# A change to a kernel

A Trainium2 kernel in raw Bass. Each change is traced through the code before it is run; then its result is given, and at the end why.

## The inputs

The reference program's inputs, by name, type and shape:

~~~text
L0_attn_x: float32 [2, 1024, 128]
L0_attn_time_maa_x: float32 [128]
L0_attn_time_maa: float32 [4, 1, 1, 128]
L0_attn_maa_w1: float32 [128, 128]
L0_attn_maa_w2: float32 [4, 32, 128]
L0_attn_decay_w1: float32 [64, 128]
L0_attn_decay_w2: float32 [64, 128]
L0_attn_aaa_w1: float32 [16, 128]
L0_attn_aaa_w2: float32 [16, 128]
L0_attn_kkk_w1: float32 [16, 128]
L0_attn_kkk_w2: float32 [16, 128]
L0_attn_gate_w1: float32 [128, 128]
L0_attn_gate_w2: float32 [128, 128]
L0_attn_ma_w1: float32 [16, 128]
L0_attn_ma_w2: float32 [16, 128]
L0_attn_mk_w1: float32 [16, 128]
L0_attn_mk_w2: float32 [16, 128]
L0_attn_time_decay: float32 [128]
L0_attn_time_faaaa: float32 [128]
L0_attn_time_aaaaa: float32 [128]
L0_attn_time_misc_a: float32 [128]
L0_attn_time_misc_k: float32 [128]
L0_attn_Wr: float32 [128, 128]
L0_attn_Wk: float32 [128, 128]
L0_attn_Wv: float32 [128, 128]
L0_attn_Wo: float32 [128, 128]
L0_attn_ln_w: float32 [128]
L0_attn_ln_b: float32 [128]
L0_ffn_Wqkv: float32 [6, 128, 3072]
L0_ffn_q_scale: float32 [6, 64]
L0_ffn_k_scale: float32 [6, 64]
L0_ffn_Wo: float32 [6, 1024, 128]
L0_ffn_ln_g: float32 [6, 128]
L0_ffn_ln_b: float32 [6, 128]
L0_ffn_W1: float32 [6, 128, 682]
L0_ffn_b1: float32 [6, 682]
L0_ffn_W2: float32 [6, 341, 128]
L0_ffn_b2: float32 [6, 128]
~~~

## The kernel

This version passes the check below. Parts that the changes do not touch are left out, as marked.

~~~python
from collections import namedtuple
from contextlib import ExitStack
import numpy as np
import concourse.bass as bass
from concourse import mybir
from concourse.bass import ds
F32 = mybir.dt.float32
BF16 = mybir.dt.bfloat16
ALU = mybir.AluOpType
ACT = mybir.ActivationFunctionType
AX = mybir.AxisListType.X
P = 128
B, T, C = 2, 1024, 128
N = B * T
HEADS, HS = 16, 8
GROUP = 512
GROUPS = N // GROUP
CHUNK = 32
CHUNKS = N // CHUNK
SEQ_CHUNKS = T // CHUNK
Y_EPS, NORM_FLOOR, LN_EPS = 0.00064, 1e-12, 1e-5
DEPTH, DH, WINDOW = 6, 64, 32
AH = 16
INNER = AH * DH
PAIRS = AH // 2
FF = int(C * 4 * 2 / 3)
FF_PARTS = [(at, min(P, FF - at)) for at in range(0, FF, P)]
BLOCKS = N // P
SEQ_BLOCKS = T // P
# ... lines 30 to 33 left out
class Signal:
    def __init__(self, signals, name, per=1, credit=0):
        self.sem, self.per, self.credit = signals.semaphore(name), per, credit
    def after(self, turn, part=None):
        return (turn + self.credit) * self.per + (self.per if part is None else part)
class PhaseSignals(ExitStack):
# ... lines 40 to 42 left out
    def semaphore(self, name):
# ... lines 44 to 46 left out
        sem = self.semaphore(name)
# ... lines 48 to 65 left out
V_MAAX, V_MAA, V_DECAY, V_AAAAA, V_MISCA, V_MISCK, V_FAAAA, V_LNW, V_LNB, V_ONE, V_YEPS, V_LNEPS, V_FLOOR, V_NFLOOR, V_NAAAAA = \
# ... lines 67 to 70 left out
def build_projections(nc, a, t, loads, banks, v_dram, v_rep, xx, mix):
    with PhaseSignals(nc) as sems, ExitStack() as ctx:
        def sig(name, **kw):
            return Signal(sems, name, **kw)
# ... lines 75 to 87 left out
        xm_made = [sig(f"xm_made{g}") for g in range(4)]
# ... lines 89 to 117 left out
        def cols(tile, j):
# ... lines 119 to 226 left out
        def _(act):
# ... lines 228 to 239 left out
            for name, j in order:
                if name in ("a", "g2"):
                    act.wait_ge(done[name].sem, j + 1)
                if name == "a":
# ... lines 244 to 246 left out
                    nc.scalar.activation(unheld[:, g_of[j]], bank("a", j)[:, :], ACT.Sigmoid, scale=-1.0,
                                         bias=vecs[:, V_NAAAAA:V_NAAAAA + 1]).then_inc(a_made.sem, 1)
# ... lines 249 to 260 left out
                for out, (r0, r1), func, column in outs:
                    bias = 0.0 if column is None else vecs[r0:r1, column:column + 1]
                    nc.scalar.activation(out[r0:r1, cols(out, j)], bank(name, j)[r0:r1, :], func, bias=bias).then_inc(made.sem, 1)
def build_steps(nc, a, sems, ctx, t, banks, v_dram, v_rep, state, y, zy, x_mid, x):
    def sig(name, **kw):
        return Signal(sems, name, **kw)
    def sb(name, shape):
        return ctx.enter_context(nc.sbuf_tensor(name, shape, F32))
    W = HS * CHUNKS
    RATE = float(np.exp(-0.5))
# ... lines 271 to 295 left out
    EIGHT, QUAD, HEADS_IN = 8, 32, 4
# ... lines 297 to 316 left out
        sig(n) for n in ("stat_made", "mv_made", "ln_log", "ln_made", "normed", "mid_turned", "x_copied"))
    U_BANKS, Y_BANKS, S_BANKS = (banks[0], banks[1]), (banks[2], banks[3]), (banks[4], banks[5])
# ... lines 319 to 321 left out
    O_BANKS = CHAIN_BANKS
    PART_BANKS, CENTRE_BANKS, VAR_BANKS = (banks[7], banks[4], banks[0], banks[5]), (banks[2], banks[0]), (banks[3], banks[7])
# ... lines 324 to 349 left out
    def sync(sp):
        for j in range(1, GROUPS):
            if j >= 2:
                sp.wait_ge(vk_added.sem, STEPS * (j - 1))
            for h in range(HEADS):
                part = slice(HS * h, HS * (h + 1))
# ... lines 356 to 361 left out
    def scalar(act):
# ... lines 363 to 387 left out
        def decays(j):
            nc.scalar.activation(decay[:, CHUNKS + GROUP * j:CHUNKS + GROUP * (j + 1)], t["w"][:, g_of[j]], ACT.Exp,
                                 scale=-RATE).then_inc(decay_made.sem, 1)
# ... lines 391 to 420 left out
        def shift_bonus(j):
            act.wait_ge(bonus_made.sem, GROUPS)
            out = bonus[:, g_of[j]]
            nc.scalar.activation(out, out, ACT.Identity, bias=vecs[:, V_LNB:V_LNB + 1]).then_inc(bonus_shifted.sem, 1)
# ... lines 425 to 427 left out
        def inverse_y(j):
            act.wait_ge(var_product.sem, place(j) + 1)
            nc.scalar.activation(ysq[:, g_of[j]], VAR_BANKS[place(j) % 2][:, :], ACT.Ln, scale=1.0 / HS,
                                 bias=vecs[:, V_YEPS:V_YEPS + 1]).then_inc(y_log.sem, 1)
            act.wait_ge(y_log.sem, place(j) + 1)
            nc.scalar.activation(ysq[:, g_of[j]], ysq[:, g_of[j]], ACT.Exp, scale=-0.5).then_inc(y_recip.sem, 1)
        def inverse_ln(j):
            var = ln_mv[:, PER * j:PER * (j + 1), 1]
            act.wait_ge(mv_made.sem, PER * (place(j) + 1))
            nc.scalar.activation(var, var, ACT.Ln, bias=vecs[:, V_LNEPS:V_LNEPS + 1]).then_inc(ln_log.sem, 1)
            act.wait_ge(ln_log.sem, place(j) + 1)
            nc.scalar.activation(var, var, ACT.Exp, scale=-0.5).then_inc(ln_made.sem, 1)
        def copy_x(j):
# ... lines 441 to 443 left out
            for part, at in ((slice(0, 64), t0), (slice(64, P), t0 + 1)):
                nc.scalar.activation(x[part, s, at:at + GROUP], CENTRE_BANKS[place(j) % 2][part, :], ACT.Copy).then_inc(x_copied.sem, 1)
# ... lines 446 to 485 left out
    def vector(dve):
        nc.vector.memset(decay[:, 0:CHUNKS], 1.0).then_inc(edged.sem, 1)
        nc.vector.tensor_scalar(bonus_ones[:, :], t["headones"][:, :], vecs[:, V_FAAAA:V_FAAAA + 1], None, ALU.mult).then_inc(constants_made.sem, 1)
        nc.vector.scalar_tensor_tensor(out=head_centring[:, :], in0=t["headones"][:, :], scalar=-1.0 / HS, in1=t["ident"][:, :],
                                       op0=ALU.mult, op1=ALU.add).then_inc(constants_made.sem, 1)
        nc.vector.tensor_copy(rows(S_BANKS[1][:, :]), t["rowmask"][:, :].unsqueeze(2).to_broadcast([P, HS, CHUNKS])).then_inc(s_set.sem, 1)
        def soft_sum(j):
            dve.wait_ge(z_log.sem, j + 1)
            dve.wait_ge(z_relu.sem, j + 1)
            nc.vector.tensor_tensor(Z_BANK[:, :], Z_BANK[:, :], relu_z[:, :], ALU.add).then_inc(soft.sem, 1)
        def soft_gate(j):
            dve.wait_ge(soft.sem, soft.after(j, 1))
            nc.vector.scalar_tensor_tensor(out=Z_BANK[:, :], in0=Z_BANK[:, :], scalar=0.5, in1=t["mk"][:, g_of[j]],
                                           op0=ALU.add, op1=ALU.mult).then_inc(soft.sem, 1)
        def soft_growth(j):
            dve.wait_ge(soft.sem, soft.after(j, 2))
            nc.vector.scalar_tensor_tensor(out=Z_BANK[:, :], in0=t["w"][:, g_of[j]], scalar=RATE, in1=Z_BANK[:, :],
                                           op0=ALU.mult, op1=ALU.subtract).then_inc(soft.sem, 1)
        def unit_kk(j):
            dve.wait_ge(kk_norm.sem, j + 1)
            nc.vector.tensor_tensor(KK_BANK[:, :], KK_BANK[:, :], t["kkraw"][:, g_of[j]], ALU.mult).then_inc(kk_unit.sem, 1)
        def gated_kk(j):
# ... lines 508 to 510 left out
            nc.vector.tensor_tensor(ka[:, :], KK_BANK[:, :], t["a"][:, g_of[j]], ALU.mult).then_inc(kk_gated.sem, 1)
        def steps_a(j):
# ... lines 513 to 516 left out
            nc.vector.tensor_tensor(a_step[:, g_of[j]], KK_BANK[:, :], decay[:, g_of[j]], ALU.mult).then_inc(a_made.sem, 1)
        def steps_k(j):
            dve.wait_ge(gain_made.sem, j + 1)
            nc.vector.tensor_tensor(k_step[:, g_of[j]], Z_BANK[:, :], t["k"][:, g_of[j]], ALU.mult).then_inc(k_made.sem, 1)
        def steps_b(j):
            dve.wait_ge(growth_made.sem, j + 1)
            dve.wait_ge(kk_gated.sem, j + 1)
            nc.vector.scalar_tensor_tensor(out=b_step[:, g_of[j]], in0=Z_BANK[:, :], scalar=-1.0, in1=ka[:, :],
                                           op0=ALU.mult, op1=ALU.mult).then_inc(b_made.sem, 1)
        def steps_r(j):
            dve.wait_ge(decay_again.sem, j + 1)
            nc.vector.tensor_tensor(r_step[:, g_of[j]], Z_BANK[:, :], t["r"][:, g_of[j]], ALU.mult).then_inc(r_made.sem, 1)
        def times_a(p, l):
# ... lines 530 to 536 left out
            nc.vector.tensor_tensor(rows(m[:, p, :]), rows(S_BANKS[p][:, :]), step(a_step, l), ALU.mult).then_inc(s_a[p].sem, 1)
        def times_b(p, l):
            dve.wait_ge(u_product[p].sem, l + p)
            dve.wait_ge(b_made.sem, l // STEPS + 1)
            nc.vector.tensor_tensor(rows(ub[:, p, :]), rows(U_BANKS[p][:, :]), step(b_step, l), ALU.mult).then_inc(ub_made[p].sem, 1)
        def renew0(l):
            if l:
                dve.wait_ge(vk_added.sem, l + 1)
                dve.wait_ge(s_copied.sem, l)
                nc.vector.tensor_tensor(S_BANKS[0][:, :], S_BANKS[0][:, :], ubvk[:, :], ALU.add).then_inc(s_new[0].sem, 1)
# ... lines 547 to 549 left out
        def renew1(l):
            dve.wait_ge(ub_made[1].sem, l + 1)
            nc.vector.tensor_tensor(S_BANKS[1][:, :], S_BANKS[1][:, :], ub[:, 1, :], ALU.add).then_inc(s_new[1].sem, 1)
        def times_r(l):
# ... lines 554 to 557 left out
            nc.vector.tensor_tensor(m2[:, l % 2, :, 1, :], rows(S_BANKS[1][:, :]), step(r_step, l), ALU.mult).then_inc(s_r[1].sem, 1)
# ... lines 559 to 570 left out
        def end_g():
            dve.wait_ge(s_new[1].sem, CHUNK)
            dve.wait_ge(ub_made[0].sem, CHUNK - 1)
            nc.vector.tensor_tensor(rows(G_BANK[:, :]), rows(S_BANKS[1][:, :]), last, ALU.mult).then_inc(g_set.sem, 1)
        def spread_g_first(s):
# ... lines 576 to 579 left out
            nc.vector.tensor_tensor(by_heads(spread[:, cs, :]), in_heads(g, EIGHT), head_mask(EIGHT), ALU.mult).then_inc(g_spread_first.sem, 1)
# ... lines 581 to 588 left out
        def end_h():
            dve.wait_ge(s_copied.sem, CHUNK)
            dve.wait_ge(s_new[0].sem, CHUNK)
            nc.vector.tensor_tensor(rows(state[:, 0, :]), rows(S_BANKS[0][:, :]), last, ALU.mult).then_inc(ended.sem, 1)
# ... lines 593 to 615 left out
        def next_start(n):
            for s in range(B):
# ... lines 618 to 621 left out
                nc.vector.tensor_tensor(start[:, c + 1, :], CHAIN_BANKS[s][:, 0:HS], H[:, c, :], ALU.add).then_inc(started.sem, 1)
        def whole_y(j):
            dve.wait_ge(y_part.sem, place(j) + 1)
            nc.vector.tensor_tensor(y[:, g_of[j]], PART_BANKS[j][:, :], y[:, g_of[j]], ALU.add).then_inc(y_full.sem, 1)
        def unit_y(j):
            dve.wait_ge(y_recip.sem, place(j) + 1)
            nc.vector.scalar_tensor_tensor(out=yc[:, g_of[j]], in0=CENTRE_BANKS[place(j) % 2][:, :], scalar=vecs[:, V_LNW:V_LNW + 1],
                                           in1=ysq[:, g_of[j]], op0=ALU.mult, op1=ALU.mult).then_inc(y_unit.sem, 1)
        def gate_y(j):
# ... lines 631 to 633 left out
            nc.vector.tensor_tensor(y_j, y_j, bonus[:, g_of[j]], ALU.add).then_inc(y_biased.sem, 1)
            dve.wait_ge(y_biased.sem, place(j) + 1)
            nc.vector.tensor_tensor(y_j, y_j, t["g"][:, g_of[j]], ALU.mult).then_inc(y_gated.sem, 1)
        def add_x(j):
# ... lines 638 to 640 left out
            nc.vector.tensor_tensor(x_j, O_BANKS[place(j) % 2][:, :].rearrange("p (n c) -> p n c", c=C), x_j, ALU.add).then_inc(summed.sem, 1)
# ... lines 642 to 647 left out
        def norm_x(j):
            dve.wait_ge(ln_made.sem, place(j) + 1)
            for n in range(PER * j, PER * (j + 1)):
                nc.vector.tensor_scalar(x_mid[:, n, :], x_tok[:, n, :], ln_mv[:, n, 0:1], ln_mv[:, n, 1:2],
                                        ALU.subtract, ALU.mult).then_inc(normed.sem, 1)
# ... lines 653 to 681 left out
    def gpsimd(pool):
        def times_k(l):
# ... lines 684 to 687 left out
            nc.gpsimd.tensor_tensor(out=vk_of(l), in0=vk_of(l), in1=step(k_step, l), op=ALU.mult).then_inc(vk_made.sem, 1)
        def add_vk(l):
# ... lines 690 to 693 left out
            nc.gpsimd.tensor_tensor(out=rows(ubvk[:, :]), in0=rows(ub[:, 0, :]), in1=vk_of(l), op=ALU.add).then_inc(vk_added.sem, 1)
        def times_r(l):
# ... lines 696 to 699 left out
            nc.gpsimd.tensor_tensor(out=m2[:, l % 2, :, 0, :], in0=rows(s_copy[:, l % 2, :]), in1=step(r_step, l), op=ALU.mult).then_inc(s_r[0].sem, 1)
        def r_times_k(j):
            pool.wait_ge(r_made.sem, j + 1)
            nc.gpsimd.tensor_tensor(out=rk[:, g_of[j]], in0=r_step[:, g_of[j]], in1=k_step[:, g_of[j]], op=ALU.mult).then_inc(rk_made.sem, 1)
# ... lines 704 to 716 left out
        def spread_g(e, s):
# ... lines 718 to 720 left out
            nc.gpsimd.tensor_tensor(out=by_heads(spread[:, cs, :]), in0=in_heads(g, EIGHT), in1=head_mask(EIGHT), op=ALU.mult).then_inc(g_spread.sem, 1)
        def spread_start(c0, c1):
# ... lines 723 to 725 left out
            for s in range(B):
# ... lines 727 to 729 left out
                nc.gpsimd.tensor_tensor(out=by_heads(spread[:, cs, :]), in0=in_heads(start[:, cs, :], c1 - c0), in1=head_mask(c1 - c0),
                                        op=ALU.mult).then_inc(start_spread.sem, 1)
        def make_bonus(j):
            pool.wait_ge(rk_read.sem, j + 1)
            pool.wait_ge(ub_made[1].sem, CHUNK)
            nc.gpsimd.tensor_tensor(out=by_token(bonus, j), in0=by_step(rk[:, g_of[j]]), in1=by_step(t["v"][:, g_of[j]]),
                                    op=ALU.mult).then_inc(bonus_made.sem, 1)
# ... lines 737 to 748 left out
    def tensor(pe):
# ... lines 750 to 790 left out
        def last_y(i):
# ... lines 792 to 795 left out
            mm = nc.tensor.matmul(Y_BANKS[(CHUNK - 1) % 2][:, 0:2 * CHUNKS], t["collect"][:, P * i:P * (i + 1)],
                                  m2[:, (CHUNK - 1) % 2, i, :, :].rearrange("p s c -> p (s c)"), start=(i == 0), stop=(i == HS - 1))
            if i == HS - 1:
                mm.then_inc(y_product.sem, 1)
        def quads(out, left, right, cols):
            for q in range(P // QUAD):
                part = slice(QUAD * q, QUAD * (q + 1))
                mm = nc.tensor.matmul(out[part, cols], left[part], right[part], start=True, stop=True, skip_group_check=True)
            return mm
        def chain(n):
            for s in range(B):
# ... lines 807 to 815 left out
                quads(CHAIN_BANKS[s], prop[:, c, :], start[:, c, :], slice(0, HS)).then_inc(chain_product.sem, 1)
        def part_of_starts(c0, c1):
            for n in range(c0, c1):
                for s in range(B):
# ... lines 820 to 827 left out
                    mm = quads(PART_BANKS[j], spread[:, SEQ_CHUNKS * s + n, :], zy[:, s, CHUNK * n:CHUNK * (n + 1)], slice(at, at + CHUNK))
                    if n % (SEQ_CHUNKS // 2) == SEQ_CHUNKS // 2 - 1:
                        mm.then_inc(y_part.sem, 1)
# ... lines 831 to 842 left out
        def project(j):
# ... lines 844 to 848 left out
            for i, n in enumerate(range(PER * j, PER * (j + 1))):
                mm = nc.tensor.matmul(O_BANKS[place(j) % 2][:, C * i:C * (i + 1)], yc[:, P * n:P * (n + 1)], t["w_o"][:, :], start=True, stop=True)
            mm.then_inc(o_product.sem, 1)
        def turn_x(j):
# ... lines 853 to 855 left out
            for i, n in enumerate(range(PER * j, PER * (j + 1))):
# ... lines 857 to 895 left out
PAIR = 2
BLOCK_PAIRS = BLOCKS // PAIR
PT = PAIR * P
RING = WINDOW + PAIR * P
V_SLOTS = 4
QUARTERS = PAIRS // 2
LAYER_WIDTHS = (("wqkv", 3 * INNER), ("wo", INNER), ("w1", 2 * FF), ("w2", len(FF_PARTS) * C), ("qk_gain", 4 * DH))
def build_stream(nc, a, sems, ctx, banks, x, x_mid, early, mixed, out):
    def sb(name, shape, dt=F32):
        return ctx.enter_context(nc.sbuf_tensor(name, list(shape), dt))
    def sig(name, per=1, credit=2):
        return Signal(sems, name, per, credit)
    def two(name, shape):
        return [sb(f"{name}{u}", shape) for u in range(2)]
    ident, masks_f, spread_f, norm_gb, eps, b1, b2, tables, spread16, mask16, centring, mean_ones, floor, minus_floor = (
        early[n] for n in ("ident", "mask_f", "spread_f", "norm_gb", "eps", "b1", "b2", "tables", "spread16", "mask16", "centring", "mean_ones",
                           "floor", "minus_floor"))
    xf = sb("xf", (P, N))
    wqkv, wo, w1, w2, qk_gain = ((early[name], sb(f"{name}_1", (P, width))) for name, width in LAYER_WIDTHS)
    gains, v_tok = two("gains", (P, 4, DH)), [sb(f"v_tok{u}", (P, INNER)) for u in range(V_SLOTS)]
    squares = sb("squares", (P, 2 * INNER))
    rot = sb("rot", (P, 3, 2 * INNER))
    turned, qk, rnorm = rot[:, 1, :], (rot[:, 0, :], rot[:, 2, :]), two("rnorm", (P, 2 * AH))
    q_T, k_T = sb("q_T", (P, PAIRS, P)), sb("k_T", (P, PAIRS, RING))
    v_shift = two("v_shift", (P, INNER))
    probs, p_T = two("probs", (P, PAIRS, 2, DH)), two("p_T", (P, 2, AH, WINDOW))
    p_blocks = sb("p_blocks", (P, 2, AH, WINDOW))
# ... lines 923 to 929 stand in the diff
    LAYER_LOADS = 5
    w_loaded = sig("w_loaded", per=16 * LAYER_LOADS, credit=0)
    cleared = sig("cleared", credit=0)
    CLEARED = 2
    cleared_early = sig("cleared_early", credit=0)
    CLEARED_EARLY = 3
    x_ready = sig("x_ready", per=2, credit=BLOCK_PAIRS)
    gains_made = sig("gains_made")
    qk_product, v_product, squared = sig("qk_product", per=4), sig("st_v_product", per=2), sig("squared", per=4)
    rotated, rot_added, ss_made, above_floor = sig("rotated", per=4), sig("rot_added", per=4), sig("ss_made", per=2), sig("above_floor")
    rnorm_log, rnorm_made, qk_made, v_read = sig("rnorm_log"), sig("rnorm_made"), sig("qk_made", per=2), sig("v_read", per=2)
    v_placed, p_placed = sig("v_placed", per=2 * 16), sig("p_placed", per=2 * WINDOWS * 16)
    q_turned, qT_made, k_turned, kT_made, halo_made = sig("q_turned", per=2), sig("qT_made", per=2), sig("k_turned", per=2), sig("kT_made", per=2), sig("halo_made")
    s_product, peak_made, shifted, exp_made = sig("s_product"), sig("peak_made", per=2), sig("shifted", per=2), sig("exp_made")
    total_made, p_normed, p_turned = sig("total_made", per=2), sig("p_normed"), sig("p_turned")
# ... lines 945 to 951 stand in the diff
    QK_BANKS = Q_BANKS + K_BANKS
    S_BANKS, T_BANKS = (banks[4], banks[5]), (banks[6], banks[7])
    LAST = STREAM - 1
    LAST_PAIR = LAST // PAIR
    LAST_S_BANKS, BESIDE_FF_BANK, FINAL_BANKS = (banks[0], banks[1]), banks[2], S_BANKS
    FINAL_PARTS = ((0, 4), (4, 8), (8, 12), (12, 14), (14, 16))
    final_stats, final_mv = sb("fi_stats", (P, BLOCKS, 6)), sb("fi_mv", (P, BLOCKS, 2))
    f_turned, f_added, f_counted, f_gathered, f_log, f_inverted, f_normed, f_stored = (
        sig(n, credit=0) for n in ("fi_turned", "fi_added", "fi_counted", "fi_gathered", "fi_log", "fi_inverted", "fi_normed", "fi_stored"))
# ... lines 961 to 964 left out
    def ff_bank(m):
        return BESIDE_FF_BANK if m == LAST_PAIR - 1 else FF_BANK
    def layer_cols(tile, n, width, at=0, size=None):
        return tile[(n // BLOCKS) % 2][:, at:at + (width if size is None else size)]
# ... lines 969 to 973 left out
    def halves(buf, m):
        s, t0 = (PAIR * m % BLOCKS) // SEQ_BLOCKS, P * (PAIR * m % SEQ_BLOCKS)
        return [(slice(0, 64), buf[0:64, s, t0:t0 + PT]), (slice(64, P), buf[64:P, s, t0 + 1:t0 + 1 + PT])]
    def ring_at(n):
        return WINDOW + P * (n % 2)
    def stream(turn):
        for n in range(STREAM):
# ... lines 981 to 983 left out
            def pair(lag, stage, *which):
                if 0 <= n - lag < STREAM and (n - lag) % PAIR == PAIR - 1:
                    stage((n - lag) // PAIR, *which)
            turn(at, pair)
    def load_layer(sp, layer, slot):
        for tile, name, width in ((wqkv, "wqkv", 3 * INNER), (wo, "wo", INNER), (w1, "w1", 2 * FF), (w2, "w2", len(FF_PARTS) * C)):
            sp.dma_start(tile[slot][:, :], a[name][ds(layer, 1), :, :].rearrange("l p n -> p (l n)")).then_inc(w_loaded.sem, 16)
        sp.dma_start(qk_gain[slot][:, :], a["qk_gain"][ds(layer, 1), :].to_broadcast([P, 4 * DH])).then_inc(w_loaded.sem, 16)
    def load_early(sp):
        for tile, name in ((ident, "ident"), (masks_f, "mask"), (spread_f, "mask_spread"), (norm_gb, "norm_gb"), (eps, "eps"), (b1, "b1"), (b2, "b2")):
            sp.dma_start(tile[:, :], a[name]).then_inc(const_loaded.sem, 16)
        for h in range(2):
            part = slice(SEQ_BLOCKS // 2 * h, SEQ_BLOCKS // 2 * (h + 1))
            sp.dma_start(tables[:, part, :], a["tables"][:, part, :]).then_inc(const_loaded.sem, 16)
        load_layer(sp, 0, 0)
    def sync(sp):
# ... lines 1000 to 1006 left out
        def place_p(n):
            sp.wait_ge(p_turned.sem, p_turned.after(n))
            sp.wait_ge(o_product.sem, o_product.after(n - 2))
            sp.wait_ge(p_placed.sem, p_placed.after(n - 1))
            for w in range(WINDOWS):
                for half in range(2):
                    row = DH * (w // 2) + WINDOW * half
                    sp.dma_start(p_T[n % 2][row:row + WINDOW, w % 2, :, :], p_blocks[WINDOW * w:WINDOW * (w + 1), half, :, :]).then_inc(p_placed.sem, 16)
# ... lines 1015 to 1019 left out
        for s in (v_placed, p_placed):
            sp.sem_inc(s.sem, s.credit * s.per)
# ... lines 1022 to 1026 left out
        for layer in range(1, DEPTH - 1):
            for n in range(EARLY):
                place(layer * BLOCKS + n)
            sp.wait_ge(x_ready.sem, x_ready.after(layer * BLOCK_PAIRS - 1))
            sp.wait_ge(w_loaded.sem, w_loaded.after(layer))
            load_layer(sp, layer + 1, (layer + 1) % 2)
            for n in range(EARLY, BLOCKS):
                place(layer * BLOCKS + n)
        for n in range(BLOCKS - 1):
            place((DEPTH - 1) * BLOCKS + n)
# ... lines 1037 to 1047 left out
    def gpsimd(pool):
        for s in (gains_made, rot_added, qk_made, halo_made, p_normed):
            pool.sem_inc(s.sem, s.credit * s.per)
# ... lines 1051 to 1056 left out
        def table_gains(n):
            pool.wait_ge(w_loaded.sem, w_loaded.after(n // BLOCKS))
            pool.wait_ge(rotated.sem, rotated.after(n - 2))
            nc.gpsimd.tensor_tensor(out=gains[n % 2][:, :, :].rearrange("p f d -> p (f d)"),
                                    in0=tables[:, ds(n % SEQ_BLOCKS, 1), :].rearrange("p n c -> p (n c)"),
                                    in1=layer_cols(qk_gain, n, 4 * DH), op=ALU.mult).then_inc(gains_made.sem, 1)
        def add_turned(n, i):
            part = slice(INNER * i, INNER * (i + 1))
            pool.wait_ge(rotated.sem, rotated.after(n, 2 * (i + 1)))
            half = DH // 2
            for f in range(2):
                to, frm = slice(half * f, half * (f + 1)), slice(half * (1 - f), half * (2 - f))
                out = by_head(qk[n % 2][:, part])[:, :, to]
                nc.gpsimd.tensor_tensor(out=out, in0=out, in1=by_head(turned[:, part])[:, :, frm], op=ALU.add).then_inc(rot_added.sem, 1)
        def unit(n, i):
            u, half = n % 2, slice(INNER * i, INNER * (i + 1))
            pool.wait_ge(rnorm_made.sem, rnorm_made.after(n))
            pool.wait_ge(rot_added.sem, rot_added.after(n, 2 * (i + 1)))
            nc.gpsimd.tensor_tensor(out=by_head(qk[u][:, half]), in0=by_head(qk[u][:, half]),
                                    in1=rnorm[u][:, AH * i:AH * (i + 1)].unsqueeze(2).to_broadcast([P, AH, DH]),
                                    op=ALU.mult).then_inc(qk_made.sem, 1)
# ... lines 1078 to 1085 left out
        def unit_probs(n):
            u = n % 2
            pr = probs[u][:, :, :, :].rearrange("p a b d -> p (a b) d")
            pool.wait_ge(total_made.sem, total_made.after(n))
            nc.gpsimd.tensor_tensor(out=pr, in0=pr, in1=total[u][:, :].unsqueeze(2).to_broadcast([P, AH, DH]),
                                    op=ALU.mult).then_inc(p_normed.sem, 1)
        def turn(at, pair):
# ... lines 1093 to 1105 left out
    def tensor(pe):
        for s in (qk_product, v_product, q_turned, k_turned, s_product, o_product, y_product, cent_product,
                  var_product, gate_product, a_product, y2_product):
            pe.sem_inc(s.sem, s.credit * s.per)
# ... lines 1110 to 1112 left out
        def project_qk(n, i):
            if i == 0:
                pe.wait_ge(x_ready.sem, x_ready.after(n // PAIR - BLOCK_PAIRS))
                pe.wait_ge(w_loaded.sem, w_loaded.after(n // BLOCKS))
                pe.wait_ge(rotated.sem, rotated.after(n - 1))
# ... lines 1118 to 1121 left out
            if i == 3:
                pe.wait_ge(rotated.sem, rotated.after(n, 1))
            nc.tensor.matmul(QK_BANKS[i][:, :], shifted_tokens(x, n, P), layer_cols(wqkv, n, 3 * INNER, 512 * i, 512),
                             start=True, stop=True).then_inc(qk_product.sem, 1)
        def project_v(n, i):
            pe.wait_ge(rotated.sem, rotated.after(n, 2 + i))
            nc.tensor.matmul(V_BANKS[i][:, :], shifted_tokens(x, n, P), layer_cols(wqkv, n, 3 * INNER, 2 * INNER + 512 * i, 512),
                             start=True, stop=True).then_inc(v_product.sem, 1)
        def transposes(outs, turned, source, read, n):
            for i in range(PAIRS):
                if i % 4 == 0:
                    pe.wait_ge(read.sem, read.after(n, i // 4 + 1))
                mm = nc.tensor.transpose(outs[i // 4][:, P * (i % 4):P * (i % 4 + 1)], source[:, P * i:P * (i + 1)], ident[:, :])
                if i % 4 == 3:
                    mm.then_inc(turned.sem, 1)
        def turn_q(n):
            pe.wait_ge(qk_made.sem, qk_made.after(n, 1))
            if n == LAST:
                pe.wait_ge(rotated.sem, rotated.after(n))
# ... lines 1141 to 1146 left out
        def masks(n):
            mask = mask16[:, ds(0 if n % SEQ_BLOCKS == 0 else 1, 1), :]
            for p in range(2):
                rows = slice(DH * p, DH * (p + 1))
# ... lines 1151 to 1153 left out
        def scores(n, q):
# ... lines 1155 to 1157 left out
            for a_ in (2 * q, 2 * q + 1):
                for w in range(WINDOWS):
                    for p in range(2):
                        at, rows = WINDOW * w, slice(DH * p, DH * (p + 1))
                        keys = ring_at(n) - WINDOW + at
                        mm = nc.tensor.matmul(s_banks(n)[p][at:at + WINDOW, 2 * WINDOW * a_:2 * WINDOW * (a_ + 1)],
                                              q_T[rows, a_, at:at + WINDOW], k_T[rows, a_, keys:keys + 2 * WINDOW],
                                              start=False, stop=True, skip_group_check=True)
            if q == QUARTERS - 1:
                mm.then_inc(s_product.sem, 1)
        def outputs(n, q):
            if q == 0:
                if n < LAST - 1:
                    pe.wait_ge(shifted.sem, shifted.after(n + 1))
                elif n == LAST - 1:
                    pe.wait_ge(kT_made.sem, kT_made.after(LAST))
                else:
                    pe.wait_ge(shifted.sem, shifted.after(n))
                pe.wait_ge(v_read.sem, v_read.after(n))
                pe.wait_ge(v_placed.sem, v_placed.after(n))
                pe.wait_ge(p_placed.sem, p_placed.after(n))
            for a_ in (2 * q, 2 * q + 1):
                for turn_ in range(2):
                    v = v_tok[n % V_SLOTS] if turn_ else v_shift[n % 2]
                    for g in range(2):
                        for p in range(2):
                            rows, head = slice(DH * g, DH * (g + 1)), 2 * a_ + p
                            at = DH * a_ + WINDOW * turn_
                            mm = nc.tensor.matmul(o_banks(n)[g][DH * p:DH * (p + 1), at:at + WINDOW], v[rows, DH * head:DH * (head + 1)],
# ... lines 1187 to 1192 stand in the diff
                pe.wait_ge(oT_made.sem, oT_made.after(n + 1))
                if m == LAST_PAIR - 1:
                    pe.wait_ge(v_read.sem, v_read.after(LAST))
                elif m == LAST_PAIR:
# ... lines 1197 to 1202 stand in the diff
            if h == 1:
                mm.then_inc(y_product.sem, 1)
        def centres(m):
            pe.wait_ge(xm_made.sem, xm_made.after(m))
            nc.tensor.matmul(ff_bank(m)[:, 0:PT], centring[:, :], shifted_tokens(xm, PAIR * m, PT), start=True, stop=True).then_inc(cent_product.sem, 1)
        def variances(m):
            pe.wait_ge(cent_squared.sem, cent_squared.after(m))
            nc.tensor.matmul(ff_bank(m)[:, PT:2 * PT], mean_ones[:, :], cent_sq[:, :], start=True, stop=True).then_inc(var_product.sem, 1)
        def up(m, parts, at, made):
            for j, i in enumerate(parts):
                f0, size = FF_PARTS[i]
                mm = nc.tensor.matmul(ff_bank(m)[0:size, PT * j:PT * (j + 1)], layer_cols(w1, PAIR * m, 2 * FF, at + f0, size), xn_T[:, :],
                                      start=True, stop=True)
            mm.then_inc(made.sem, 1)
        def up_gate_full(m):
            pe.wait_ge(xnT_made.sem, xnT_made.after(m))
            up(m, (0, 1), FF, gate_product)
        def up_gate_tail(m):
            pe.wait_ge(gate_made.sem, gate_made.after(m, 2))
            up(m, (2,), FF, gate_product)
        def up_a_full(m):
            pe.wait_ge(gate_made.sem, gate_made.after(m))
            up(m, (0, 1), 0, a_product)
        def up_a_tail(m):
            pe.wait_ge(ff_made.sem, ff_made.after(m, 2))
            up(m, (2,), 0, a_product)
        def down(m):
            pe.wait_ge(ff_made.sem, ff_made.after(m))
            for i, (_, size) in enumerate(FF_PARTS):
                w = layer_cols(w2, PAIR * m, len(FF_PARTS) * C, C * i, C)
                mm = nc.tensor.matmul(ff_bank(m)[:, 0:PT], w[0:size], ff_T[0:size, i, :], start=(i == 0), stop=(i == len(FF_PARTS) - 1))
            mm.then_inc(y2_product.sem, 1)
        def turn(at, pair):
            at(1, project_v, 1)
            at(2, turn_k)
            pair(6, up_gate_tail)
            at(2, turn_q)
            at(0, project_qk, 0)
            pair(6, up_a_full)
            pair(5, variances)
            at(0, project_qk, 1)
            pair(6, up_a_tail)
# ... lines 1245 to 1250 left out
            pair(5, up_gate_full)
            pair(6, down)
            at(0, project_qk, 3)
            at(0, project_v, 0)
            pair(4, project_o, 0)
            pair(4, project_o, 1)
# ... lines 1257 to 1260 left out
            pair(4, centres)
        stream(turn)
        def final_turn(part):
            n0, n1 = FINAL_PARTS[part]
            pe.wait_ge(oT_made.sem, oT_made.after(LAST - 1))
            if part >= 2:
                pe.wait_ge(f_added.sem, part - 1)
            pe.wait_ge(x_ready.sem, x_ready.after((DEPTH - 1) * BLOCK_PAIRS + n1 // PAIR - 1))
            for n in range(n0, n1):
                mm = nc.tensor.transpose(FINAL_BANKS[part % 2][:, C * (n - n0):C * (n - n0 + 1)], xf[:, P * n:P * (n + 1)], ident[:, :])
            mm.then_inc(f_turned.sem, 1)
# ... lines 1272 to 1305 left out
        variances(m)
        up_a_tail(m - 1)
        final_turn(2)
        down(m - 1)
        up_gate_full(m)
        up_gate_tail(m)
        up_a_full(m)
        final_turn(3)
        up_a_tail(m)
        down(m)
# ... lines 1316 to 1322 stand in the diff
        act.wait_ge(cleared_early.sem, CLEARED_EARLY)
        act.wait_ge(*mixed)
        def square(n, i):
            act.wait_ge(ss_made.sem, ss_made.after(n - 1, i // 2 + 1))
            act.wait_ge(qk_product.sem, qk_product.after(n, i + 1))
            nc.scalar.activation(squares[:, 512 * i:512 * (i + 1)], QK_BANKS[i][:, :], ACT.Square).then_inc(squared.sem, 1)
        def inverse_norms(n):
            r = rnorm[n % 2][:, :]
            act.wait_ge(ss_made.sem, ss_made.after(n))
            nc.scalar.activation(r, r, ACT.Relu, bias=minus_floor[:, :]).then_inc(above_floor.sem, 1)
            act.wait_ge(above_floor.sem, above_floor.after(n))
            nc.scalar.activation(r, r, ACT.Ln, bias=floor[:, :]).then_inc(rnorm_log.sem, 1)
            act.wait_ge(rnorm_log.sem, rnorm_log.after(n))
            nc.scalar.activation(r, r, ACT.Exp, scale=-0.5).then_inc(rnorm_made.sem, 1)
# ... lines 1337 to 1352 left out
        def exponent(n):
            act.wait_ge(shifted.sem, shifted.after(n))
            pr = probs[n % 2][:, :, :, :].rearrange("p a b d -> p (a b d)")
            nc.scalar.activation(pr, pr, ACT.Exp, scale=QK_SCALE).then_inc(exp_made.sem, 1)
        def read_o(n):
            act.wait_ge(y_product.sem, y_product.after(n // PAIR - 1))
            act.wait_ge(o_product.sem, o_product.after(n))
            at = P * (n % PAIR)
            for g in range(2):
                nc.scalar.activation(o_T[:, :, at + DH * g:at + DH * (g + 1)], o_banks(n)[g][:, :].rearrange("p (a t) -> p a t", t=DH),
                                     ACT.Copy).then_inc(oT_made.sem, 1)
        def square_cent(m):
            act.wait_ge(cent_product.sem, cent_product.after(m))
            act.wait_ge(var_product.sem, var_product.after(m - 1))
# ... lines 1367 to 1388 stand in the diff
        def gelu_tail(m):
            gelu(m, 2)
        def logs_and_exps(m):
            nc.scalar.preload_act_table_set("natural_log_exp_and_others")
        def turn(at, pair):
            at(2, read_k)
            pair(6, gelu_tail)
            at(2, read_q)
            at(1, read_v, 1)
            at(0, square, 0)
            pair(5, inverse_sigma)
# ... lines 1400 to 1406 stand in the diff
            pair(5, gelu_full)
            at(3, read_o)
            pair(4, square_cent)
            at(0, read_v, 0)
        stream(turn)
        def final_inverse(part, n0, n1):
            var = final_mv[:, n0:n1, 1]
            act.wait_ge(f_gathered.sem, n1)
            nc.scalar.activation(var, var, ACT.Ln, bias=eps[:, :]).then_inc(f_log.sem, 1)
            act.wait_ge(f_log.sem, part + 1)
            nc.scalar.activation(var, var, ACT.Exp, scale=-0.5).then_inc(f_inverted.sem, 1)
        m = LAST_PAIR
        inverse_norms(LAST)
        read_v(LAST, 1)
# ... lines 1421 to 1427 stand in the diff
        gelu_full(m - 2)
        gelu_tail(m - 2)
        logs_and_exps(m - 2)
        read_o(LAST - 2)
# ... lines 1432 to 1438 stand in the diff
        gelu_tail(m - 1)
        logs_and_exps(m - 1)
# ... lines 1441 to 1447 stand in the diff
        final_inverse(1, 12, 14)
        final_inverse(2, 14, 16)
    def vector(dve):
        for tile, value in ((mean_ones, 1.0 / C), (floor, NORM_FLOOR ** 2), (minus_floor, -NORM_FLOOR ** 2)):
            nc.vector.memset(tile[:, :], value).then_inc(cleared_early.sem, 1)
# ... lines 1453 to 1459 stand in the diff
        dve.wait_ge(cleared_early.sem, CLEARED_EARLY)
        def rotate(n, i):
            u = n % 2
            dve.wait_ge(squared.sem, squared.after(n, i + 1))
            if i == 0:
                dve.wait_ge(gains_made.sem, gains_made.after(n))
                dve.wait_ge(q_turned.sem, q_turned.after(n - 2))
            if i == 2:
                dve.wait_ge(k_turned.sem, k_turned.after(n - 2))
            if i % 2 == 0:
                dve.wait_ge(rot_added.sem, rot_added.after(n - 1, 2 * (i // 2 + 1)))
            cols, src = slice(512 * i, 512 * (i + 1)), by_head(QK_BANKS[i][:, :])
            both = rot[:, u:u + 2, cols].rearrange("p f (h d) -> p f h d", d=DH)
            pair_of_gains = gains[u][:, 2 * (i // 2):2 * (i // 2) + 2, :]
            nc.vector.tensor_tensor(both, src.unsqueeze(1).to_broadcast([P, 2, 8, DH]), pair_of_gains.unsqueeze(2).to_broadcast([P, 2, 8, DH]),
                                    ALU.mult).then_inc(rotated.sem, 1)
        def norms(n, h):
            dve.wait_ge(squared.sem, squared.after(n, 2 * h + 2))
            dve.wait_ge(qk_made.sem, qk_made.after(n - 2))
            nc.vector.reduce_sum(rnorm[n % 2][:, AH * h:AH * (h + 1)], by_head(squares[:, INNER * h:INNER * (h + 1)]), AX).then_inc(ss_made.sem, 1)
        def peaks(n):
            dve.wait_ge(s_product.sem, s_product.after(n))
            for p in range(2):
                s = s_banks(n)[p][:, :].rearrange("p (a k) -> p a k", a=PAIRS)
                nc.vector.reduce_max(peak[n % 2][:, p, :], s, AX).then_inc(peak_made.sem, 1)
        def shifts(n):
            dve.wait_ge(p_turned.sem, p_turned.after(n - 2))
            for p in range(2):
                s = s_banks(n)[p][:, :].rearrange("p (a k) -> p a k", a=PAIRS)
                dve.wait_ge(peak_made.sem, peak_made.after(n, p + 1))
                nc.vector.tensor_tensor(probs[n % 2][:, :, p, :], s, peak[n % 2][:, p, :].unsqueeze(2).to_broadcast([P, PAIRS, DH]),
                                        ALU.subtract).then_inc(shifted.sem, 1)
        def totals(n):
            u = n % 2
            dve.wait_ge(exp_made.sem, exp_made.after(n))
            dve.wait_ge(p_normed.sem, p_normed.after(n - 2))
            nc.vector.reduce_sum(total[u][:, :], probs[u][:, :, :, :].rearrange("p a b d -> p (a b) d"), AX).then_inc(total_made.sem, 1)
            dve.wait_ge(total_made.sem, total_made.after(n, 1))
            nc.vector.reciprocal(total[u][:, :], total[u][:, :]).then_inc(total_made.sem, 1)
        def turn_p(n):
# ... lines 1500 to 1520 stand in the diff
            gated(m, 1)
        def gated_tail(m):
            gated(m, 2)
        def add_ffn(m):
            layer = m // BLOCK_PAIRS
            dve.wait_ge(y2_product.sem, y2_product.after(m))
            if layer < DEPTH - 1:
                outs = [to for _, to in halves(x, m)]
            else:
                t0 = PT * (m % BLOCK_PAIRS)
                outs = [xf[0:64, t0:t0 + PT], xf[64:P, t0:t0 + PT]]
            for to, (rows, mid) in zip(outs, halves(xm, m)):
                nc.vector.scalar_tensor_tensor(out=to, in0=ff_bank(m)[rows, 0:PT], scalar=b2[rows, layer:layer + 1], in1=mid,
                                               op0=ALU.add, op1=ALU.add).then_inc(x_ready.sem, 1)
        def turn(at, pair):
            at(3, turn_p)
            pair(6, gated_full)
            at(0, rotate, 0)
            pair(5, norm_x)
            pair(6, gated_tail)
# ... lines 1541 to 1543 left out
            pair(6, add_ffn)
# ... lines 1545 to 1548 left out
            pair(4, add_attention)
            at(0, norms, 1)
        stream(turn)
        def final_add(part):
            n0, n1 = FINAL_PARTS[part]
            dve.wait_ge(f_turned.sem, part + 1)
            nc.vector.tensor_tensor(x_mid[:, n0:n1, :], FINAL_BANKS[part % 2][:, 0:C * (n1 - n0)].rearrange("p (n c) -> p n c", c=C),
                                    x_mid[:, n0:n1, :], ALU.add).then_inc(f_added.sem, 1)
            dve.wait_ge(f_added.sem, part + 1)
# ... lines 1558 to 1562 left out
        def final_norm(part, n0, n1):
            dve.wait_ge(f_inverted.sem, part + 1)
            for n in range(n0, n1):
                nc.vector.tensor_scalar(x_mid[:, n, :], x_mid[:, n, :], final_mv[:, n, 0:1], final_mv[:, n, 1:2],
                                        ALU.subtract, ALU.mult).then_inc(f_normed.sem, 1)
# ... lines 1568 to 1600 left out
def early_tiles(sb):
    e = {"ident": sb("st_ident", (P, P)), "mask_f": sb("masks_f", (P, 2 * 2 * WINDOW)), "spread_f": sb("mask_spread_f", (P, P)),
         "norm_gb": sb("norm_gb", (P, 2 * DEPTH)), "eps": sb("eps", (P, 1)), "b1": sb("b1", (P, DEPTH * 2 * len(FF_PARTS))), "b2": sb("b2", (P, DEPTH)),
         "tables": sb("tables", (P, SEQ_BLOCKS, 4 * DH)), "spread16": sb("mask_spread16", (P, P), BF16), "mask16": sb("mask16", (P, 2, 2 * WINDOW), BF16),
         "centring": sb("centring", (P, P)), "mean_ones": sb("mean_ones", (P, P)), "floor": sb("norm_floor", (P, 1)), "minus_floor": sb("norm_minus_floor", (P, 1))}
    for name, width in LAYER_WIDTHS:
        e[name] = sb(f"{name}_0", (P, width))
    return e
def build_program(nc, a, out):
    with ExitStack() as ctx:
        def sb(name, shape, dt=F32):
            return ctx.enter_context(nc.sbuf_tensor(name, list(shape), dt))
        banks = [ctx.enter_context(nc.psum_tensor(f"bank{i}", [P, GROUP], F32)) for i in range(8)]
        x_mid, x = sb("x_mid", (P, BLOCKS, C)), sb("x", (P, B, T + 1))
        early = early_tiles(sb)
# ... lines 1616 to 1652 left out
def layouts(L):
# ... lines 1654 to 1664 left out
    for col, name in ((V_DECAY, "time_decay"), (V_AAAAA, "time_aaaaa"), (V_MISCA, "time_misc_a"), (V_MISCK, "time_misc_k"),
                      (V_FAAAA, "time_faaaa"), (V_LNW, "ln_w"), (V_LNB, "ln_b")):
        vecs[:, col] = asn("L0_attn_" + name)
# ... lines 1668 to 1694 left out
def stream_layouts(L):
# ... lines 1696 to 1700 left out
    wo = asn("Wo").reshape(DEPTH, PAIRS, P, C).transpose(0, 2, 1, 3)
    out["wo"] = np.ascontiguousarray(wo.reshape(DEPTH, P, INNER))
    out["w1"] = np.ascontiguousarray(asn("W1"))
# ... lines 1704 to 1706 left out
    b1 = np.zeros((DEPTH, 2, len(FF_PARTS) * P), f)
# ... lines 1708 to 1716 left out
    scale = base[None, :] ** ((np.arange(T, dtype=f) - T // 2) / f(WINDOW // 2))[:, None]
    cos, sin = np.cos(freqs), np.sin(freqs)
    parts = []
# ... lines 1720 to 1744 left out
~~~

## The check

Each version is built for the chip and then run in the instruction-level simulator with its race detector on. The run must end, and the outputs must be finite and agree with the reference within bounds. A version can fail by a data race, a semaphore race, a deadlock, NaN or inf, wrong values, a read of memory that it has not written, or a refusal by the build. The simulator fills memory that was never written with NaN and refuses most reads of bytes that still belong to an earlier tile. The race detector takes semaphore waits and drains, with what follows from them, as order. Queue order serves between TensorE's matmuls and transposes, except in the row-tile case below; on another engine it does not order a compute instruction's write after an earlier compute instruction's read, whatever the distance. It also counts as data races, when nothing orders them, two engines on one PSUM bank and 32-partition quadrant, reads included; two matmuls from different row tiles of one tiling mode into one bank and quadrant; and two Pool instructions in which different Q7 cores both read or both write the same 16 partitions, the cores being counted from each operand's start partition. A wait on an engine's compute instruction covers its earlier compute instructions. Most reads of SBUF or PSUM bytes last written under another tensor's name are refused, padding included.

## Change 1, to the kernel above

~~~diff
--- before.py
+++ after.py
@@ -923,7 +923,8 @@
     o_T = sb("o_T", (P, PAIRS, PT))
     peak, total = two("peak", (P, 2, PAIRS)), two("total", (P, AH))
     xm = sb("xm", (P, B, T + 1))
-    cent_sq, rstd, xn, xn_T = (sb(n, (P, PT)) for n in ("cent_sq", "rstd", "xn", "xn_T"))
+    cent_sq, rstd, xn_T = (sb(n, (P, PT)) for n in ("cent_sq", "rstd", "xn_T"))
+    b1_shifted = two("b1_shifted", (P, 2 * len(FF_PARTS)))
     gate_T, ff_T = sb("gate_T", (P, len(FF_PARTS), PT)), sb("ff_T", (P, len(FF_PARTS), PT))
     CONSTS = 9
     const_loaded, masks_made = sig("const_loaded", credit=0), sig("masks_made", credit=0)
@@ -945,7 +946,8 @@
     o_product, oT_made = sig("st_o_product", credit=V_SLOTS), sig("oT_made", per=2)
     y_product, xm_made, cent_product = sig("st_y_product"), sig("xm_made", per=2), sig("cent_product")
     cent_squared, var_product, var_log, rstd_made = sig("cent_squared"), sig("st_var_product"), sig("var_log"), sig("rstd_made")
-    x_normed, xnT_made = sig("x_normed"), sig("xnT_made")
+    xnT_made = sig("xnT_made")
+    shift_product, b1_made = sig("shift_product", credit=0), sig("b1_made", credit=0)
     gate_product, gate_made, a_product = sig("up_gate_product", per=2), sig("gate_made", per=3), sig("up_a_product", per=2)
     ff_made, y2_product = sig("ff_made", per=3), sig("y2_product")
     Q_BANKS, K_BANKS, V_BANKS, FF_BANK = (banks[1], banks[2]), (banks[0], banks[1]), (banks[2], banks[0]), banks[3]
@@ -1187,6 +1189,14 @@
                                                   p_T[n % 2][rows, turn_, head, :], start=True, stop=True, skip_group_check=True)
             if q == QUARTERS - 1:
                 mm.then_inc(o_product.sem, 1)
+        def shift_up(m):
+            layer = m // BLOCK_PAIRS
+            for i, (f0, size) in enumerate(FF_PARTS):
+                for half in range(2):
+                    mm = nc.tensor.matmul(FF_BANK[0:size, PT + len(FF_PARTS) * half + i:PT + len(FF_PARTS) * half + i + 1],
+                                          layer_cols(w1, PAIR * m, 2 * FF, FF * half + f0, size),
+                                          norm_gb[:, layer + DEPTH:layer + DEPTH + 1], start=True, stop=True)
+            mm.then_inc(shift_product.sem, 1)
         def project_o(m, h):
             n = PAIR * m
             if h == 0:
@@ -1197,6 +1207,8 @@
                     pe.wait_ge(x_ready.sem, x_ready.after(m - 2))
                 else:
                     pe.wait_ge(x_ready.sem, x_ready.after(m - 1))
+            if h == 0 and m % BLOCK_PAIRS == 0:
+                shift_up(m)
             for i in range(PAIRS // 2 * h, PAIRS // 2 * (h + 1)):
                 mm = nc.tensor.matmul(ff_bank(m)[:, 0:PT], layer_cols(wo, n, INNER, C * i, C), o_T[:, i, :],
                                       start=(i == 0), stop=(i == PAIRS - 1))
@@ -1316,7 +1328,7 @@
         final_turn(4)
     def scalar(act):
         for s in (squared, above_floor, rnorm_log, rnorm_made, v_read, qT_made, kT_made, exp_made, oT_made,
-                  cent_squared, var_log, rstd_made, xnT_made, gate_made):
+                  cent_squared, var_log, rstd_made, gate_made):
             act.sem_inc(s.sem, s.credit * s.per)
         act.wait_ge(const_loaded.sem, 16 * CONSTS)
         act.wait_ge(cleared.sem, CLEARED)
@@ -1367,22 +1379,17 @@
             nc.scalar.activation(cent_sq[:, :], ff_bank(m)[:, 0:PT], ACT.Square).then_inc(cent_squared.sem, 1)
         def inverse_sigma(m):
             act.wait_ge(var_product.sem, var_product.after(m))
-            act.wait_ge(x_normed.sem, x_normed.after(m - 1))
+            act.wait_ge(xnT_made.sem, xnT_made.after(m - 1))
             nc.scalar.activation(rstd[:, :], ff_bank(m)[:, PT:2 * PT], ACT.Ln, bias=eps[:, :]).then_inc(var_log.sem, 1)
             act.wait_ge(var_log.sem, var_log.after(m))
             nc.scalar.activation(rstd[:, :], rstd[:, :], ACT.Exp, scale=-0.5).then_inc(rstd_made.sem, 1)
-        def affine(m):
-            act.wait_ge(x_normed.sem, x_normed.after(m))
-            act.wait_ge(a_product.sem, a_product.after(m - 1))
-            layer = m // BLOCK_PAIRS
-            nc.scalar.activation(xn_T[:, :], xn[:, :], ACT.Identity, scale=norm_gb[:, layer:layer + 1],
-                                 bias=norm_gb[:, layer + DEPTH:layer + DEPTH + 1]).then_inc(xnT_made.sem, 1)
         def gelu(m, i):
-            size, col = FF_PARTS[i][1], (m // BLOCK_PAIRS) * 2 * len(FF_PARTS) + len(FF_PARTS) + i
+            size, layer, col = FF_PARTS[i][1], m // BLOCK_PAIRS, len(FF_PARTS) + i
+            act.wait_ge(b1_made.sem, layer + 1)
             act.wait_ge(gate_product.sem, gate_product.after(m, 1 + i // 2))
             act.wait_ge(ff_made.sem, ff_made.after(m - 1))
             nc.scalar.activation(gate_T[0:size, i, :], ff_bank(m)[0:size, PT * (i % 2):PT * (i % 2 + 1)], ACT.Gelu,
-                                 bias=b1[0:size, col:col + 1]).then_inc(gate_made.sem, 1)
+                                 bias=b1_shifted[layer % 2][0:size, col:col + 1]).then_inc(gate_made.sem, 1)
         def gelu_full(m):
             gelu(m, 0)
             gelu(m, 1)
@@ -1400,7 +1407,6 @@
             pair(6, logs_and_exps)
             at(0, square, 1)
             at(1, inverse_norms)
-            pair(5, affine)
             at(0, square, 2)
             at(0, square, 3)
             at(2, exponent)
@@ -1421,7 +1427,6 @@
         read_k(LAST - 1)
         read_q(LAST - 1)
         inverse_sigma(m - 2)
-        affine(m - 2)
         read_q(LAST)
         exponent(LAST - 1)
         read_k(LAST)
@@ -1432,7 +1437,6 @@
         exponent(LAST)
         square_cent(m - 1)
         inverse_sigma(m - 1)
-        affine(m - 1)
         read_o(LAST - 1)
         read_o(LAST)
         gelu_full(m - 1)
@@ -1441,7 +1445,6 @@
         square_cent(m)
         inverse_sigma(m)
         final_inverse(0, 0, 12)
-        affine(m)
         gelu_full(m)
         gelu_tail(m)
         logs_and_exps(m)
@@ -1453,7 +1456,7 @@
         dve.wait_ge(*mixed)
         for tile in (xm[64:P, :, 0:1], v_tok[V_SLOTS - 1][P - WINDOW:P, :]):
             nc.vector.memset(tile, 0.0).then_inc(cleared.sem, 1)
-        for s in (x_ready, rotated, ss_made, peak_made, shifted, total_made, p_turned, xm_made, x_normed, ff_made):
+        for s in (x_ready, rotated, ss_made, peak_made, shifted, total_made, p_turned, xm_made, xnT_made, ff_made):
             dve.sem_inc(s.sem, s.credit * s.per)
         dve.wait_ge(const_loaded.sem, 16 * CONSTS)
         dve.wait_ge(cleared.sem, CLEARED)
@@ -1500,21 +1503,35 @@
             dve.wait_ge(p_normed.sem, p_normed.after(n))
             dve.wait_ge(p_placed.sem, p_placed.after(n - 1))
             nc.vector.transpose(p_blocks[:, :, :, :], probs[n % 2][:, :, :, :].rearrange("t a p (g k) -> t g (a p) k", k=WINDOW)).then_inc(p_turned.sem, 1)
+        def shift_b1(layer):
+            cols = 2 * len(FF_PARTS)
+            dve.wait_ge(shift_product.sem, layer + 1)
+            for size, parts in ((P, (0, 1)), (FF_PARTS[-1][1], (2,))):
+                for half in range(2):
+                    part = slice(len(FF_PARTS) * half + parts[0], len(FF_PARTS) * half + parts[-1] + 1)
+                    add = nc.vector.tensor_tensor(b1_shifted[layer % 2][0:size, part], FF_BANK[0:size, PT:PT + cols][:, part],
+                                                  b1[0:size, cols * layer:cols * (layer + 1)][:, part], ALU.add)
+            add.then_inc(b1_made.sem, 1)
         def add_attention(m):
+            if m % BLOCK_PAIRS == 0:
+                shift_b1(m // BLOCK_PAIRS)
             dve.wait_ge(y_product.sem, y_product.after(m))
             for (rows, to), (_, old) in zip(halves(xm, m), halves(x, m)):
                 nc.vector.tensor_tensor(to, ff_bank(m)[rows, 0:PT], old, ALU.add).then_inc(xm_made.sem, 1)
         def norm_x(m):
             dve.wait_ge(rstd_made.sem, rstd_made.after(m))
-            dve.wait_ge(xnT_made.sem, xnT_made.after(m - 1))
-            nc.vector.tensor_tensor(xn[:, :], ff_bank(m)[:, 0:PT], rstd[:, :], ALU.mult).then_inc(x_normed.sem, 1)
+            dve.wait_ge(a_product.sem, a_product.after(m - 1))
+            layer = m // BLOCK_PAIRS
+            nc.vector.scalar_tensor_tensor(out=xn_T[:, :], in0=ff_bank(m)[:, 0:PT], scalar=norm_gb[:, layer:layer + 1], in1=rstd[:, :],
+                                           op0=ALU.mult, op1=ALU.mult).then_inc(xnT_made.sem, 1)
         def gated(m, i):
-            size, col = FF_PARTS[i][1], (m // BLOCK_PAIRS) * 2 * len(FF_PARTS) + i
+            size, layer = FF_PARTS[i][1], m // BLOCK_PAIRS
+            dve.wait_ge(b1_made.sem, layer + 1)
             dve.wait_ge(a_product.sem, a_product.after(m, 1 + i // 2))
             dve.wait_ge(gate_made.sem, gate_made.after(m, i + 1))
             dve.wait_ge(y2_product.sem, y2_product.after(m - 1))
             nc.vector.scalar_tensor_tensor(out=ff_T[0:size, i, :], in0=ff_bank(m)[0:size, PT * (i % 2):PT * (i % 2 + 1)],
-                                           scalar=b1[0:size, col:col + 1], in1=gate_T[0:size, i, :],
+                                           scalar=b1_shifted[layer % 2][0:size, i:i + 1], in1=gate_T[0:size, i, :],
                                            op0=ALU.add, op1=ALU.mult).then_inc(ff_made.sem, 1)
         def gated_full(m):
             gated(m, 0)
~~~

### Trace

1. Hunks in order.
- Tiles: `xn` goes; `b1_shifted` is two SBUF tiles of (128, 6).
- Signals: `x_normed` goes; `shift_product` and `b1_made` arrive with per 1, credit 0.
- TensorE: `shift_up(m)` is six matmuls into `FF_BANK` (`banks[3]`), columns 256 to 261.
- `project_o` calls `shift_up` when `h == 0 and m % BLOCK_PAIRS == 0`.
- ScalarE no longer gives the credit of `xnT_made`.
- `inverse_sigma` waits on `xnT_made`; `affine` is deleted; `gelu` waits on `b1_made` and takes its bias from `b1_shifted`.
- Four hunks remove calls of `affine`.
- VectorE gives the credit of `xnT_made`.
- `shift_b1` reads `FF_BANK` and `b1` and writes `b1_shifted`; `add_attention` calls it first; `norm_x` writes `xn_T`; `gated` reads `b1_shifted`.

2. Numbers. `FF = int(128 * 4 * 2 / 3)` = 341, so `FF_PARTS` = (0,128), (128,128), (256,85). `PT` = 256, `BLOCKS` = 16, `BLOCK_PAIRS` = 8. With six layers m runs 0 to 47, and `shift_up` fires at m = 0, 8, 16, 24, 32, 40. `ff_bank(m)` differs from `FF_BANK` only at `LAST_PAIR - 1` = 46, so at each of these m both names mean bank 3.

3. Arithmetic. The old path gives W1ᵀ(γ·c·rstd + β) + b1, the new one W1ᵀ(γ·c·rstd) + (W1ᵀβ + b1). In `shift_up`, lhsT is `w1[:, FF * half + f0 : +size]`, (128, size), and rhs is `norm_gb[:, layer + DEPTH]`, (128, 1), the old bias column. The output column is 256 + 3·half + i. Half 0 is the a part (`up(m, ..., 0, a_product)`), half 1 the gate part (`at = FF`). `gelu` takes column 3 + i and `gated` column i, the old offsets inside one layer's six columns of `b1`. The values agree up to fp32 rounding.

4. Bytes written before read. `shift_b1` has parts (0,1) on 128 rows and part 2 on 85 rows: half 0 gives `slice(0,2)` and `slice(2,3)`, half 1 `slice(3,5)` and `slice(5,6)`. Columns 258 and 261 are written on rows 0:85 and read on rows 0:85. `gelu(m, 2)` and `gated(m, 2)` read `[0:size]` = 85 rows. No unwritten row is touched. `shift_b1` and `norm_x` each take one tensor input from PSUM, and their SBUF operands start at partition 0, so the operands are legal.

5. Can `shift_up` overwrite bank 3 while pair m−1 still uses it? It stands after the waits of `project_o(m, 0)`, among them `pe.wait_ge(x_ready.sem, x_ready.after(m - 1))`, the `else` branch for m = 8. That count is met by `add_ffn(m - 1)` on VectorE, which waited for `y2_product`, hence `down`, `ff_made` and `gate_made` of m−1. All ScalarE and VectorE use of the bank for m−1 lies behind it. `wo` and `w1` of a layer come from the same `load_layer`, and `project_qk` waited on `w_loaded.after(n // BLOCKS)` earlier on TensorE. The TensorE wait that covers `const_loaded`, needed for `norm_gb`, would be in lines 1110 to 1112, which are left out.

6. Written-bits. Each of the six matmuls has `start=True, stop=True`. The first matmul of the `wo` group has `start=(i == 0)` and follows them. The Trainium skill's page "PSUM — Partial Sum Buffer" states that such a matmul clears bits over the bank and leaves the data alone. Columns 256 to 261 therefore keep their values, and no `start=True` falls inside the open group for columns 0:256.

7. Who is on bank 3 once `shift_product` rises? Take m = 0. TensorE issues the six matmuls, the last with `mm.then_inc(shift_product.sem, 1)`. It then goes directly into `for i in range(PAIRS // 2 * h, ...)`: four matmuls into `ff_bank(m)[:, 0:PT]`, then four more from `project_o(0, 1)`, all on 128 partitions. No wait on `b1_made` stands between them; the diff adds that wait only to `gelu` and `gated`.

VectorE runs `add_attention(0)`. It calls `shift_b1(0)`, whose only wait is `dve.wait_ge(shift_product.sem, layer + 1)` = 1, and then reads `FF_BANK[0:size, PT:PT + cols]` four times. The line `dve.wait_ge(y_product.sem, y_product.after(m))` comes after that call.

8. Does an earlier VectorE wait place `shift_b1` after the eight `wo` matmuls? It would have to be a wait on a TensorE increment that covers the last matmul of `project_o(m, 1)`, directly or through another engine.
- In the TensorE turn, `pair(4, project_o, 0)` and `pair(4, project_o, 1)` are near the end, after `project_qk 3` and `project_v 0`. Only lines 1257 to 1260 and `pair(4, centres)` follow.
- `pair(4, add_attention)` runs in the same turn number on VectorE, n = 5 for m = 0.
- The printed VectorE stages before it are `turn_p`, `rotate`, and the pair stages at lag 6 and 5 that fire. At n = 5, the lag-6 stages need n − 6 ≥ 0 and do not fire, and lag 5 gives n − 5 = 0, which is even, so `norm_x` does not fire.
- `rotate(n, i)` waits on `squared`, which follows `project_qk(n, i)`, issued before `project_o`.
- `turn_p` waits on `p_normed` and `p_placed` of earlier blocks.
- Lines 1257 to 1260 and 1545 to 1548 are left out.

On the printed lines the reads of columns 256 to 261 and the TensorE writes of columns 0:256 have no order in either direction. The same PSUM page states that two engines on one bank and quadrant collide even on disjoint columns, and the check counts that pair as a data race. Both sides cover all four quadrants. The pattern repeats at m = 8, 16, 24, 32 and 40.

9. Later writers of columns 256 onward. `variances(m)` waits for `cent_squared`, which follows `centres`, `xm_made` and `add_attention`. A wait on the later VectorE instruction covers `shift_b1`, so this overwrite is ordered.

10. Slots of `b1_shifted`. Layer 2 rewrites slot 0 at m = 16. `shift_product` = 3 follows `x_ready.after(15)`, well behind the last layer-0 readers at m = 7. Readers wait for `b1_made` ≥ layer + 1, raised by the last add, which covers the other three.

11. Waits that left with `affine`.
- `a_product.after(m - 1)` moves into `norm_x`; it covers the gate and a matmuls that read `xn_T`.
- `inverse_sigma(m)` now waits for `xnT_made.after(m - 1)` = (m + 1) + 1. With credit 2 that is met at m = 0 by the credit, and at m = 1 by `norm_x(0)`, the reader of `rstd`.
- `up_gate_full` overwrites columns 0:512 after `xnT_made.after(m)`, which is the `norm_x` read itself.
- The credit is still given once. `up_a_tail(m - 1)` depends on `gated_full(m - 1)`, a stage that fires one turn before `norm_x(m)`, so the printed stream shows no cycle. The VectorE tail in lines 1568 to 1600 is left out.

12. Weighing. Steps 3 to 6 and 9 to 11 close on printed lines. Step 8 stays open: VectorE's reads of bank 3 in `shift_b1(0)` are unordered against the `wo` matmuls into the same bank, first at m = 0, and the lack of order holds on every schedule. Values should survive in the simulator, so the forecast is a PSUM bank conflict reported as a data race. Only a covering wait in the omitted turn lines would remove it.

Verdict before the run: it fails with a data race (chance of passing: 10 in 100).

### Result

The version failed with a data race.

~~~text
PsumBankConflict: PSUM bank conflict (core 0): DVE READ(bank3) and the earlier PE WRITE(bank3) both use PSUM bank 3, partitions 0-31, and nothing orders them: the earlier instruction is PE instruction #1444 and engine DVE is only synchronized with PE instructions through #1436.
Prior Instruction I-17643 :  PE Matmult out=[dt.float32@bank3_set:[[512, 128], [1, 256]]] in=[dt.float32@o_T_set+1792:[[2048, 128], [1, 256]], dt.float32@wo_0_set+896:[[1024, 128], [1, 128]]] start_tensor_calc=False stop_tensor_calc=True tile_size=(128, 128) tile_position=(0, 0)  update:S[st_y_product]++1
Current Instruction I-9090 : DVE TensorTensor wait:S[shift_product]>=1 out=[dt.float32@b1_shifted0_set:[[6, 128], [1, 2]]] in=[dt.float32@bank3_set+256:[[512, 128], [1, 2]], dt.float32@b1_set:[[36, 128], [1, 2]]] op=AluOpType.add 
~~~

## Trying a fix

Steps 7 and 8 found this. PE #1444, which raises `st_y_product`, is the eighth `wo` matmul; #1436 is the last of `shift_up`, which `shift_product` >= 1 covers. DVE's first `shift_b1(0)` add reads `bank3` at +256. Moving the `y_product` wait ahead of the call orders both.

~~~diff
--- before.py
+++ after.py
@@ -1514,7 +1514,7 @@
             add.then_inc(b1_made.sem, 1)
         def add_attention(m):
+            dve.wait_ge(y_product.sem, y_product.after(m))
             if m % BLOCK_PAIRS == 0:
                 shift_b1(m // BLOCK_PAIRS)
-            dve.wait_ge(y_product.sem, y_product.after(m))
             for (rows, to), (_, old) in zip(halves(xm, m), halves(x, m)):
                 nc.vector.tensor_tensor(to, ff_bank(m)[rows, 0:PT], old, ALU.add).then_inc(xm_made.sem, 1)
~~~

All eight `wo` matmuls now precede the four reads, and columns 256 to 261 keep their values. `centres(m)` waits for `xm_made`, raised after those reads, so the next printed use of bank 3 is ordered. The `wo` matmuls that `shift_b1` now waits for do not need the `b1_made` that it raises, so no cycle arises. The remaining risk is hidden: the left-out VectorE tail may call `norm_x` before `gated_full` of the previous pair, a deadlock through the moved `a_product` wait. Passing is likely. Chance of passing: 86 in 100.

The patched version passed the check.

The pass confirms that ordering the four reads behind the `wo` matmuls removes the conflict, and that the feared deadlock in the left-out VectorE tail does not occur; the patched version was not run on a chip. This cures the fault, and the one edit serves all six layers. It gives up any overlap of `shift_b1` with those matmuls. The `shift_product` wait inside `shift_b1` now adds no order, since `y_product` covers it.

## Why change 1 failed

The rule comes from the message and from the Trainium skill's page "PSUM — Partial Sum Buffer": two engines on one bank and quadrant collide even on disjoint columns. Before the change, the bank 3 reads in `add_attention` all stood behind the `y_product` wait, and that protected them; the new reads were placed ahead of it. By that page a chip would be exposed too, with an error status and a risk of wrong data for the reader, if the accesses overlap in time (not run).

The trace in hindsight. Steps 7 and 8 decided it, and they hold. One sentence of step 12 is false: it says that steps 3 to 6 and 9 to 11 close on printed lines, but steps 5 and 11 each end on left-out lines.

Step 8 rested on left-out turn lines; the message settles that they hold no covering wait at m = 0. The repeat at m = 8 to 40 was not shown by a run, because the message reports m = 0 alone. Step 5 (the wait that covers `const_loaded`, for `norm_gb`) and step 11 (the VectorE tail) also rested on left-out lines; the patched version keeps that code and passes, which closes both for the simulator.

To carry over. When a small extra matmul result is parked in spare columns of a PSUM bank that TensorE goes on writing, check that every TensorE write to the same bank and quadrant is ordered against the read. Either the reader waits for that write, as in the patch, or TensorE waits for the reader before it writes again. A wait on the matmul that made the columns says nothing of the matmuls issued after it. Disjoint columns do not separate two engines on one bank and quadrant.
